# A change to a kernel

A Trainium2 kernel in raw Bass. Each change is traced through the code before it is run; then its result is given, and at the end why.

## The inputs

From the reference program:

~~~python
kernel_name = 'mk_adaln_d2_jaxref_r8_3ce3ea'
~~~

The reference program's inputs, by name, type and shape:

~~~text
L0_attn_x: float32 [16, 256, 128]
L0_attn_Wq: float32 [128, 128]
L0_attn_bq: float32 [128]
L0_attn_Wk: float32 [128, 128]
L0_attn_bk: float32 [128]
L0_attn_Wv: float32 [128, 128]
L0_attn_bv: float32 [128]
L0_attn_Wpos: float32 [128, 128]
L0_attn_Wout: float32 [128, 128]
L0_attn_bout: float32 [128]
L0_attn_u_bias: float32 [16, 8]
L0_attn_v_bias: float32 [16, 8]
L0_attn_ln_gamma: float32 [128]
L0_attn_ln_beta: float32 [128]
L0_ffn_router_w: float32 [8, 128]
L0_ffn_w_gate: float32 [8, 256, 128]
L0_ffn_w_up: float32 [8, 256, 128]
L0_ffn_w_down: float32 [8, 128, 256]
L0_c: float32 [16, 128]
L0_wmod: float32 [128, 768]
L1_attn_wq: float32 [128, 128]
L1_attn_bq: float32 [128]
L1_attn_wk: float32 [128, 128]
L1_attn_bk: float32 [128]
L1_attn_wv: float32 [128, 128]
L1_attn_bv: float32 [128]
L1_attn_wo: float32 [128, 128]
L1_attn_bo: float32 [128]
L1_ffn_w_gate: float32 [352, 128]
L1_ffn_w_up: float32 [352, 128]
L1_ffn_w_down: float32 [128, 352]
L1_c: float32 [16, 128]
L1_wmod: float32 [128, 768]
~~~

## The kernel

This version passes the check below. Parts that the changes do not touch are left out, as marked.

~~~python
import itertools
from contextlib import ExitStack
import numpy as np
import concourse.bass as bass
from concourse import mybir
F32 = mybir.dt.float32
F16 = mybir.dt.float16
I32 = mybir.dt.int32
ALU = mybir.AluOpType
ACT = mybir.ActivationFunctionType
AX_X = mybir.AxisListType.X
B, T, D = 16, 256, 128
H, DH = 16, 8
N = B * T
# ... lines 15 to 19 left out
NPOS = 2 * T - 1
ND = D + H
SCALE = float(DH) ** -0.5
C_POS, C_BD, C_ID, C_OWN, C_TOT = 0, 512, 640, 768, 784
WS = 64.0
VW = DH + 1
# ... lines 26 to 28 left out
def shape_constants():
    c = np.zeros((128, C_TOT), np.float32)
    pos = np.arange(T, dtype=np.float32)[:, None]
    div = np.exp(np.arange(0, D, 2, dtype=np.float32) * np.float32(-np.log(10000.0) / D))
    ang = (pos * div).astype(np.float32)
    near = np.stack([np.sin(ang), np.cos(ang)], -1).reshape(T, D)
    far = np.stack([np.sin(-ang), np.cos(-ang)], -1).reshape(T, D)
    c[:, C_POS:C_POS + NPOS] = np.concatenate([near[::-1], far[1:]], 0).T
    r = np.arange(128)
    c[:, C_BD:C_BD + 128] = (r[:, None] // DH == r[None, :] // DH)
    c[:, C_ID:C_ID + 128] = np.eye(128)
    own = r[:, None] % 64 // 8
    c[:, C_OWN:C_OWN + 8] = own == np.arange(8)
    c[:, C_OWN + 8:C_OWN + 16] = 7 - own == np.arange(8)
# ... lines 43 to 45 left out
        self.eng, self.sem, self.n, self.base = eng, sem, 0, 0
# ... lines 47 to 52 left out
        self.eng, self.sem, self.n = eng, sem, 0
# ... lines 54 to 58 left out
def adaln_program(nc, a, out):
    consts = nc.inline_tensor(shape_constants(), name="shape_constants").ap()
    khi_d = nc.dram_tensor("keys_high", [128, N], F16, kind="Internal").ap()
    k4_d = nc.dram_tensor("keys_strips", [H, 4, 3, DH, 1024], F16, kind="Internal").ap()
    qv_d = nc.dram_tensor("queries_position", [H, 2, DH, N], F16, kind="Internal").ap()
    qu_d = nc.dram_tensor("queries_content", [H, 2, DH, N], F16, kind="Internal").ap()
    qvb_d = nc.dram_tensor("queries_position_batched", [128, N], F16, kind="Internal").ap()
    pos_d = nc.dram_tensor("positions_split", [H, 3, DH, 512], F16, kind="Internal").ap()
# ... lines 67 to 71 left out
    def sem(name):
        return outer.enter_context(nc.semaphore(name))
    with outer:
# ... lines 75 to 84 left out
        YY = sb("YY", [128, 4 * N], F16, outer)
# ... lines 86 to 89 left out
        YP, YC = ([YY[:, (2 * i + j) * N // 2:(2 * i + j + 1) * N // 2] for j in range(2)] for i in range(2))
# ... lines 91 to 94 left out
        YPD, YCD = ([YY[:, 2 * N + T * (2 * i + j):2 * N + T * (2 * i + j + 1)] for j in range(2)] for i in range(2))
# ... lines 96 to 109 left out
        KC = [sb(f"KC{j}", [128, 4, T], F16, at) for j in range(2)]
        TB = [sb(f"TB{j}", [128, 320], F16, at) for j in range(2)]
        TM = [sb(f"TM{j}", [128, 288], F16, at) for j in range(2)]
        KM = [sb(f"KM{j}", [128, T], F16, at) for j in range(2)]
        V = sb("V", [128, B * 2 * H * VW + 32], F32, at)
        MX = [sb(f"MX{j}", [128, 32], F32, at) for j in range(2)]
        OWN = sb("OWN", [128, 16], F16, at)
# ... lines 117 to 121 left out
        NAT = [REG[:, 2048 * j:2048 * j + 2048].bitcast(F16) for j in range(6)]
# ... lines 123 to 179 left out
        ld_con, ld_pos, ld_w, ld_col = (sem(s) for s in ("ld_con", "ld_pos", "ld_w", "ld_col"))
        ld_x = [sem(f"ld_x{q}") for q in range(4)]
        ld_c = sem("ld_c")
        ld_mod = [sem(f"ld_mod{l}") for l in range(2)]
        dve, pool, act_s, pe_s = sem("dve_step"), sem("pool_step"), sem("act_step"), sem("pe_step")
        khi_first, k_first, khi_out, k_out, qvb_out, qv_out, qu_out, pos_out, ones_set, w_low, hb_done, hi_done, x_high, f_round, l_tr, l_ev, root_done, centred, scale_done, mod_ready, bias_done, o_mul, l_mul = (sem(s) for s in ("khi_first", "k_first", "khi_out", "k_out", "qvb_out", "qv_out", "qu_out", "pos_out", "ones_set", "w_low", "hb_done", "hi_done", "x_high", "f_round", "l_tr", "l_ev", "root_done", "centred", "scale_done", "mod_ready", "bias_done", "o_mul", "l_mul"))
        weights_ready, cmbt, acc_free, moe_added, loop_dve = (sem(s) for s in (
            "weights_ready", "cmbt", "acc_free", "moe_added", "loop_dve"))
        h_even, h_odd, gate_dve, norm_dve, lg_read = (sem(s) for s in ("h_even", "h_odd", "gate_dve", "norm_dve", "lg_read"))
        loop_per = [0]
        pre_ready, gap_ready, l_kkm, f_xt, f_q = (sem(s) for s in ("pre_ready", "gap_ready", "l_kkm", "f_xt", "f_q"))
        pe_prep, prep_done = sem("pe_prep"), sem("prep_done")
        h_ready, t_done, t_evac = sem("h_ready"), sem("t_done"), sem("t_evac")
        var_ready, rstd_ready = sem("var_ready"), sem("rstd_ready")
        proj, high_done, stage, v_mm, v_done = (sem(s) for s in ("proj", "high_done", "stage", "v_mm", "v_done"))
        zeroed = sem("zeroed")
        x_in = [sem(f"x_in{p}") for p in range(2)]
        y_in = [sem(f"y_in{p}") for p in range(2)]
        max_mm, max_done, neg_ready = (sem(s) for s in ("max_mm", "max_done", "neg_ready"))
        neg_in = [sem(f"neg_in{i}") for i in range(2)]
        st_mm, exp_done, pv_mm, ev_done = (sem(s) for s in ("st_mm", "exp_done", "pv_mm", "ev_done"))
        den_out, den_in, rec_ready, rec_out, rec_in, norm_done, num_out = (sem(s) for s in (
            "den_out", "den_in", "rec_ready", "rec_out", "rec_in", "norm_done", "num_out"))
        t_den_out, t_den_in, t_rec_out, t_rec_in, t_norm, t_num_out = (sem(s) for s in (
            "t_den_out", "t_den_in", "t_rec_out", "t_rec_in", "t_norm", "t_num_out"))
        o_in, o_mm, o_add = sem("o_in"), sem("o_mm"), sem("o_add")
        ld_moe, ld_l1, ld_ff = (sem(s) for s in ("ld_moe", "ld_l1", "ld_ff"))
        m_tr, m_ev, lg_mm, cmb = sem("m_tr"), sem("m_ev"), sem("lg_mm"), sem("cmb")
        gu_mm, sg_done, h_done, y_mm, acc_done = (sem(s) for s in ("gu_mm", "sg_done", "h_done", "y_mm", "acc_done"))
        l_q, l_ex, l_qd, l_kv, l_kvd, l_kk, l_kkd = (sem(s) for s in (
            "l_q", "l_ex", "l_qd", "l_kv", "l_kvd", "l_kk", "l_kkd"))
        l_nd, l_ndd, l_o, l_od = (sem(s) for s in ("l_nd", "l_ndd", "l_o", "l_od"))
        f_w, f_tr, f_ev, f_gu, f_sg, f_h, f_ht, f_hv, f_y, f_out = (sem(s) for s in (
            "f_w", "f_tr", "f_ev", "f_gu", "f_sg", "f_h", "f_ht", "f_hv", "f_y", "f_out"))
        f_ye, f_yg, x_round, f_xtr, f_wround = (sem(s) for s in ("f_ye", "f_yg", "x_round", "f_xtr", "f_wround"))
        stored = sem("stored")
        y_dense = [sem(f"y_dense{p}") for p in range(2)]
        y_wide = [sem(f"y_wide{p}") for p in range(2)]
        qvb_first, qu_first = sem("qvb_first"), sem("qu_first")
        l_feat, stored_last = sem("l_feat"), sem("stored_last")
        t_evac_dve, batched, content_first = sem("t_evac_dve"), sem("batched"), sem("content_first")
        block = outer.enter_context(nc.Block())
        x_tok = a["L0_attn_x"].rearrange("b (n l) d -> l b n d", l=IL)
        out_tok = out.rearrange("b (n l) d -> l b n d", l=IL)
        def projection(c):
            kind, chunk = (1, c) if c < 6 else (0, c - 6) if c < 14 else (1, c - 8) if c < 16 else (2, c - 16)
            return kind, chunk, banks[c if c < 4 else (0, 1, 4, 5, 2, 3)[(c - 4) % 6]]
        def natural(c, part):
            kind, chunk, bank = projection(c)
            to = NAT[2 * kind + part][:, 512 * chunk:512 * chunk + 512]
            if kind == 1:
                return to.rearrange("p (i b) -> p i b", b=B), bank.rearrange("p (b i) -> p i b", b=B)
            return to, bank
        NORMS = ((1, 0), (1, 1), (1, 2), (2, 0), (1, 3), (2, 1), (2, 2), (2, 3))
        def turn(norm, q):
            return NORMS.index((norm, q)) + 1 if norm < 3 else 8 + 4 * (norm - 3) + q + 1
        FEATURES = [("q", c) for c in range(6)] + [("k", u) for u in range(8)] + [("q", 6), ("q", 7)] + [("k", u) for u in range(8, 16)]
        def feature(kind, n):
            return FEATURES.index((kind, n))
        PARTS = (0, 1, 0)
        X_FIRST, X_LOADS = (16 * (12 + 12 + 2), 16 * (12 + 2)), 16 * (8 + 8 + 2)
        Y_LOADS, Y_DENSE = 16 * 3, 16 * 2
        def batch_pair(chunk):
            b = 8 * (chunk % 2) + chunk // 2
# ... lines 244 to 250 stand in the diff
        def value_bank(c):
            return banks[(6, 7, 4, 5, 6, 7, 0, 1)[c]]
        def maximum_banks(h, g):
            return 2 if h == 0 and g % 2 else 4
        @block.sync
        def _(sp):
            sp.dma_start(CON[:, C_BD:], consts[:, C_BD:]).then_inc(ld_con, 16)
            for l in range(2):
                sp.dma_start(CTR[0:16, l, :], a[f"L{l}_c"]).then_inc(ld_c, 16)
            def quarter(q):
                for l in range(IL):
                    sp.dma_start(R2[B * l:B * (l + 1), 8 * q:8 * q + 8, :], x_tok[l][:, 8 * q:8 * q + 8]).then_inc(ld_x[q], 16)
            sp.dma_start(WMOD[0], a["L0_wmod"]).then_inc(ld_mod[0], 16)
            quarter(0)
            quarter(1)
            sp.dma_start(WMOD[1], a["L1_wmod"]).then_inc(ld_mod[1], 16)
            quarter(2)
            for i, w in enumerate(("Wq", "Wk", "Wv", "Wpos", "Wout")):
                sp.dma_start(WN[:, i, :], a["L0_attn_" + w]).then_inc(ld_w, 16)
            quarter(3)
            for i, v in enumerate(("bq", "bk", "u_bias", "v_bias", "ln_gamma", "ln_beta")):
                src = a["L0_attn_" + v]
                src = src.rearrange("(p o) -> p o", o=1) if len(src.shape) == 1 else \
                    src.rearrange("h (d o) -> (h d) o", o=1)
                sp.dma_start(COL[:, i:i + 1], src).then_inc(ld_col, 16)
            sp.dma_start(CON[:, :C_BD], consts[:, :C_BD]).then_inc(ld_pos, 16)
            for dst, v in ((BVR, "bv"), (BOUT, "bout")):
                sp.dma_start(dst[:, :], a["L0_attn_" + v].partition_broadcast(128)).then_inc(ld_col, 16)
            def positions(h):
                p = h % 2
                src = pos_d[h]
                window = bass.AP(src.tensor, src.offset, [[64, 4], [512, 3 * DH], [1, 319]])
                sp.dma_start(TB[p][0:96, 0:319], window).then_inc(x_in[p], 16)
            def maximum_positions(h):
                p = h % 2
                src = pos_d[h, 0]
                window = bass.AP(src.tensor, src.offset, [[32, 8], [512, DH], [1, 287]])
                for half in range(2):
                    sp.dma_start(TM[p][64 * half:64 * half + 64, 0:287], window).then_inc(y_in[p], 16)
            def key_operands(h):
                sp.dma_start(KC[h % 2][0:96, :, :].rearrange("p c j -> p (c j)"),
                             k4_d[h].rearrange("w k d x -> (w k d) x")).then_inc(x_in[h % 2], 16)
            def maximum_keys(h):
                sp.dma_start(KM[h % 2][:, :], khi_d[DH * h:DH * h + DH, :].rearrange("d (n j) -> n d j", n=B))\
                    .then_inc(y_in[h % 2], 16)
            def first_position_queries(h, strips):
                p, rows = h % 2, slice(DH * h, DH * h + DH)
                for j in strips:
                    cols = slice(1024 * (3 - j), 1024 * (3 - j) + 1024)
                    for k, part in enumerate(PARTS):
                        to = 24 * j + 8 * k
                        sp.dma_start(XP[p][to:to + 8, cols], NAT[NAT_QV + part][rows, cols]).then_inc(x_in[p], 16)
            def score_queries(h):
                p = h % 2
                both, high = qv_d[h].rearrange("k d x -> (k d) x"), qv_d[h, 0]
                for j in range(4):
                    cols = slice(1024 * (3 - j), 1024 * (3 - j) + 1024)
                    sp.dma_start(XP[p][24 * j:24 * j + 16, cols], both[:, cols]).then_inc(x_in[p], 16)
                    sp.dma_start(XP[p][24 * j + 16:24 * j + 24, cols], high[:, cols]).then_inc(x_in[p], 16)
                both, high = qu_d[h].rearrange("k d x -> (k d) x"), qu_d[h, 0]
                for w in range(4):
                    cols = slice(1024 * w, 1024 * w + 1024)
                    sp.dma_start(XC[p][24 * w:24 * w + 16, cols], both[:, cols]).then_inc(x_in[p], 16)
                    sp.dma_start(XC[p][24 * w + 16:24 * w + 24, cols], high[:, cols]).then_inc(x_in[p], 16)
            sp.wait_ge(prep_done, 4)
            for k, part in enumerate((0, 0, 1)):
                sp.dma_start(pos_d[:, k, :, 0:NPOS], PT[:, part, 0:NPOS]).then_inc(pos_out, 16)
            sp.wait_ge(pos_out, 48)
            def dense_position_queries(h):
                sp.dma_start(YPD[h % 2], qvb_d[DH * h:DH * h + DH, :].rearrange("d (k x) -> k d x", x=T)).then_inc(y_dense[h % 2], 16)
            def dense_content_queries(h):
                sp.dma_start(YCD[h % 2], qu_d[h, 0].rearrange("d (n t) -> n d t", n=B)).then_inc(y_dense[h % 2], 16)
            first = slice(0, FIRST * DH)
            sp.wait_ge(zeroed, 8)
            for h in range(2):
                positions(h)
                maximum_positions(h)
            sp.wait_ge(high_done, 14)
            sp.dma_start(khi_d[first, :], NAT[NAT_K][first, :]).then_inc(khi_first, 16)
            sp.wait_ge(stage, 14)
            for h in range(2):
                for k, part in enumerate((0, 0, 1)):
                    sp.dma_start(k4_d[h, :, k].rearrange("w d x -> d w x"),
                                 NAT[NAT_K + part][DH * h:DH * h + DH, :].rearrange("p (w x) -> p w x", w=4)).then_inc(k_first, 16)
            sp.wait_ge(batched, 8)
            sp.dma_start(qvb_d[first, :], NQB[first, :]).then_inc(qvb_first, 16)
            sp.wait_ge(khi_first, 16)
            maximum_keys(0)
            sp.wait_ge(k_first, 16 * 6)
            key_operands(0)
            sp.wait_ge(qvb_first, 16)
            dense_position_queries(0)
            sp.wait_ge(stage, 16)
            first_position_queries(0, range(2))
            sp.wait_ge(qu_first, 16)
            dense_content_queries(0)
            first_position_queries(0, range(2, 4))
            maximum_keys(1)
            dense_position_queries(1)
            dense_content_queries(1)
            key_operands(1)
            sp.wait_ge(y_wide[0], 8)
            dense_position_queries(2)
            dense_content_queries(2)
            first_position_queries(1, range(4))
            sp.wait_ge(max_mm, 8)
            maximum_positions(2)
            maximum_keys(2)
            for h in range(1, H):
                if h == 1:
# ... lines 361 to 382 left out
            for i, w in enumerate(("wq", "wk", "wv", "wo")):
# ... lines 384 to 391 left out
            sp.dma_start(den_d[p].rearrange("(g x) -> g x", g=4), EV[p][DH:128:32, :]).then_inc(t_den_out, 16)
# ... lines 393 to 404 left out
            for g in range(4):
                sp.dma_start(R1[DH * h:DH * h + DH, :].rearrange("p (c g x) -> p c g x", c=4, g=4)[:, :, g],
                             EV[p][32 * g:32 * g + DH, :].rearrange("p (c x) -> p c x", c=4)).then_inc(t_num_out, 16)
            sp.wait_ge(zeroed, 9)
            for k, w in enumerate(("gate", "up")):
# ... lines 410 to 428 left out
        def _(gp):
# ... lines 430 to 440 left out
                gp.tensor_tensor(LN[:, 2, tiles], LN[:, 1, tiles], LN[:, 5, tiles], ALU.pow).then_inc(root_done, 1)
                gp.wait_ge(root_done, turn(n, q))
                gp.tensor_tensor(LN[:, 3, tiles], LN[:, 0, tiles], LN[:, 2, tiles], ALU.mult).then_inc(rstd_ready, 1)
            def residual_bias(bias, gate, x, done):
                gp.tensor_tensor(bias, bias, gate, ALU.mult).then_inc(bias_done, 1)
                gp.wait_ge(bias_done, done)
                for c in range(8):
                    t = x[:, 4 * c:4 * c + 4, :]
                    last = gp.tensor_tensor(t, t, bias.unsqueeze(1).to_broadcast([128, 4, D]), ALU.add)
                last.then_inc(bias_done, 1)
                gp.wait_ge(bias_done, done + 1)
            def residual(products, x, tmp, done):
                for c in range(8):
                    gp.wait_ge(products, c + 1)
                    gp.tensor_tensor(R2[:, 4 * c:4 * c + 4, :], tmp[c % 2].rearrange("p (n d) -> p n d", n=4),
                                     x[:, 4 * c:4 * c + 4, :], ALU.add).then_inc(done, 1)
            for n, q in NORMS:
                quarter_root(n, q)
            gp.memset(V[:, :], 1.0).then_inc(ones_set, 1)
            def batched_queries(c):
                chunk = projection(c)[1]
                gp.wait_ge(high_done, c + 1)
                for r in range(2):
                    last = gp.tensor_copy(
                        NQB[:, 2048 * r + 256 * (7 - chunk):2048 * r + 256 * (8 - chunk)].rearrange("p (w c i) -> p w c i", w=2, c=4),
                        NAT[NAT_QV][:, 512 * chunk:512 * chunk + 512].rearrange("p (i c w) -> p w c i", c=4, w=4)[:, 2 * r:2 * r + 2])
                last.then_inc(batched, 1)
            for c in (*range(6), 14, 15):
                batched_queries(c)
            rest = slice(FIRST * DH, 128)
            gp.wait_ge(khi_first, 16)
            gp.wait_ge(k_first, 16 * 6)
            gp.dma_start(khi_d[rest, :], NAT[NAT_K][rest, :]).then_inc(khi_out, 16)
            for k, part in enumerate((0, 0, 1)):
                for w in range(4):
                    gp.dma_start(k4_d[2:H, w, k], NAT[NAT_K + part][2 * DH:128, 1024 * w:1024 * w + 1024]).then_inc(k_out, 16)
# ... lines 477 to 482 stand in the diff
                    gp.dma_start(XC[1][to:to + 8, 1024 * w:1024 * w + 1024],
                                 NAT[NAT_QU + part][DH:2 * DH, 1024 * w:1024 * w + 1024]).then_inc(content_first, 16)
            for part, h in ((0, FIRST), (1, 2)):
                gp.dma_start(qu_d[h:H, part], NAT[NAT_QU + part][DH * h:128, :]).then_inc(qu_out, 16)
            gp.dma_start(qvb_d[rest, :], NQB[rest, :]).then_inc(qvb_out, 16)
            gp.wait_ge(mod_ready, 1)
            gp.wait_ge(h_ready, 8)
            gp.wait_ge(ld_col, 128)
            residual_bias(BOUT[:, :], MOD[0][:, 2, :], R2, 1)
            def sums_to_dram(h):
                gp.wait_ge(ev_done, h + 1)
                gp.dma_start(den_d[h % 2].rearrange("(g x) -> g x", g=4), EV[h % 2][DH:128:32, :]).then_inc(den_out, 16)
                gp.wait_ge(den_out, 16 * (h + 1))
                gp.dma_start(RC[h % 2][:, :], den_d[h % 2].rearrange("(p x) -> p x", p=128)).then_inc(den_in, 16)
            def normalise(h):
                p = h % 2
                gp.wait_ge(rec_ready, h + 1)
                gp.dma_start(rec_d[p].rearrange("(p x) -> p x", p=128), RC[p][:, :]).then_inc(rec_out, 16)
                gp.wait_ge(rec_out, 16 * (h + 1))
                for g in range(4):
                    gp.dma_start(RB[p][32 * g:32 * g + 32, :],
                                 rec_d[p, 1024 * g:1024 * g + 1024].partition_broadcast(32)).then_inc(rec_in, 16)
                gp.wait_ge(rec_in, 64 * (h + 1))
                gp.tensor_tensor(EV[p], EV[p], RB[p], ALU.mult).then_inc(norm_done, 1)
                gp.wait_ge(norm_done, h + 1)
                for g in range(4):
                    gp.dma_start(R1[DH * h:DH * h + DH, :].rearrange("p (c g x) -> p c g x", c=4, g=4)[:, :, g],
                                 EV[p][32 * g:32 * g + DH, :].rearrange("p (c x) -> p c x", c=4)).then_inc(num_out, 16)
            for h in range(H - 1):
                sums_to_dram(h)
                normalise(h)
            gp.wait_ge(max_mm, 8 * H)
            gp.memset(FN, 0.0).then_inc(zeroed, 1)
            for q in range(4):
                for c in (2 * q, 2 * q + 1):
                    gp.wait_ge(o_mul, c + 1)
# ... lines 519 to 525 left out
            def add_experts(tc):
                gp.wait_ge(acc_done, 8 * tc + 10)
                gp.tensor_tensor(ACC2[:, :, :], ACC[:, :, :], MOD[0][:, 5, :].unsqueeze(1).to_broadcast([128, 4, D]),
# ... lines 529 to 543 left out
            for tc in range(8):
                for e in range(E):
                    low_hidden(tc, 2 * e + 1)
                    if tc == 0:
                        if e == 0:
                            gap_exponential(0)
                        elif e == 1:
                            combine_weights(0)
                    elif e == 1:
                        add_experts(tc - 1)
                        combine_weights(tc)
                    elif e == 2:
# ... lines 556 to 573 left out
            def scale_input(q):
                k = slice(BLOCKS * q, BLOCKS * (q + 1))
                gp.wait_ge(x_round, q + 1)
                gp.tensor_tensor(XQ[:, :, :].rearrange("p n (k s) -> p (n k) s", s=16)[:, k],
                                 QS[0][:, :].rearrange("p (k s) -> p k s", s=16)[:, k],
                                 AM[2][:, k].unsqueeze(2).to_broadcast([128, BLOCKS, 16]), ALU.mult).then_inc(h_ready, 2)
            def scale_hidden(m):
# ... lines 581 to 584 left out
                gp.tensor_tensor(q, pair_buffers[v][0][:, 0:blocks],
                                 pair_buffers[v][4][:, 0:blocks].unsqueeze(2).to_broadcast([128, blocks, 16]), ALU.mult).then_inc(f_q, 1)
            def output(m):
# ... lines 588 to 590 left out
                gp.tensor_tensor(y, y, MOD[1][:, 5, :].unsqueeze(1).to_broadcast([128, n, D]), ALU.mult).then_inc(f_yg, 1)
# ... lines 592 to 611 left out
        def _(act):
# ... lines 613 to 625 left out
                    A(BY_BATCH[:, :, 32 * c:32 * c + 32], banks[4 + c % 2].rearrange("p (i b) -> p b i", b=B), ACT.Identity,
                      bias=COL[:, 5:6], scale=COL[:, 4:5]).then_inc(t_evac, 1)
            def projected(c):
                kind, chunk, bank = projection(c)
                act.wait_ge(proj, c + 1)
                A(*natural(c, 0), ACT.Identity, bias=VEC3[:, kind:kind + 1]).then_inc(high_done, 1)
            for q in range(3):
                act.wait_ge(ld_x[q], 128)
                centre_quarter(1, q, R2, centred)
            centre_quarter(2, 0, HN, h_ready)
            act.wait_ge(ld_x[3], 128)
            centre_quarter(1, 3, R2, centred)
            act.wait_ge(ld_col, 128)
            transposed_quarter(0)
            centre_quarter(2, 1, HN, h_ready)
            projected(0)
            projected(1)
            transposed_quarter(1)
            centre_quarter(2, 2, HN, h_ready)
            centre_quarter(2, 3, HN, h_ready)
            for c in range(2, 24):
                projected(c)
            def shift_row(n, half):
                act.wait_ge(neg_ready, 2 * n + half + 1)
                row = XC[n % 2][96:97, :].rearrange("p (r m c t a) -> p r c t m a", r=2, m=64, c=2, t=2)
                for r in range(2):
                    for c in range(2):
                        act.dma_start(row[:, r, c, half], NEG[half][64 * c:64 * c + 64, 8 * r:8 * r + 8]).then_inc(neg_in[half], 16)
            def first_content_queries(h):
                p, rows = h % 2, slice(DH * h, DH * h + DH)
                for w in range(4):
                    for k, part in enumerate(PARTS):
                        to = 24 * w + 8 * k
                        act.dma_start(XC[p][to:to + 8, 1024 * w:1024 * w + 1024],
                                      NAT[NAT_QU + part][rows, 1024 * w:1024 * w + 1024]).then_inc(x_in[p], 16)
            def widened(h, pieces):
                p = h % 2
                for piece in pieces:
                    j = piece % 8
                    if piece == 0:
                        act.wait_ge(y_dense[p], Y_DENSE * (h // 2 + 1))
                        act.wait_ge(max_mm, 8 * (h - 1))
                    if piece < 8:
                        to, queries = YP[p][:, :].rearrange("p (n s a) -> p s n a", n=8, s=8)[:, j], \
                            YPD[p].rearrange("p (n a) -> p n a", n=8)
                    else:
                        to, queries = YC[p][:, T * j:T * j + T], YCD[p]
                    last = A(to, queries, ACT.Copy, scale=CON[:, C_OWN + 8 - 8 * (piece // 8) + j:C_OWN + 9 - 8 * (piece // 8) + j])
                    if piece % 2:
                        last.then_inc(y_wide[p], 1)
            act.wait_ge(high_done, 24)
            act.dma_start(qu_d[0:FIRST, 0], NAT[NAT_QU][0:FIRST * DH, :]).then_inc(qu_first, 16)
            act.wait_ge(zeroed, 8)
            act.wait_ge(stage, 24)
            first_content_queries(0)
            shift_row(0, 0)
            shift_row(0, 1)
            for h in range(H):
                for u in range(8):
                    jt, up = u // 4, u % 4
                    act.wait_ge(st_mm, 8 * h + u + 1)
                    if up == 0 and h:
                        act.wait_ge(pv_mm, 2 * h + jt - 1)
                    elif u == 0:
                        act.wait_ge(khi_out, 16)
                        act.wait_ge(k_out, 16 * 12)
                    elif u == 4:
                        act.wait_ge(qv_out, 32)
                        act.wait_ge(x_in[1], X_FIRST[1])
                    A(P[jt][:, 1024 * up:1024 * up + 1024].rearrange("p (k x) -> p k x", k=2), ST[u % 2], ACT.Exp).then_inc(exp_done, 1)
                    if u < 5 and h + 2 < H:
                        widened(h + 2, range((0, 4, 7, 10, 13)[u], (4, 7, 10, 13, 16)[u]))
                    if u in (3, 6) and h + 1 < H:
                        shift_row(h + 1, (u - 3) // 3)
            for c in range(12):
                act.wait_ge(m_tr, c + 1)
                w, k4 = c // 4, slice(4 * (c % 4), 4 * (c % 4) + 4)
                t = banks[4 + c % 2][:, :].rearrange("p (w i) -> p w i", w=4)
                A(W2[w][:, 0, k4, :], t, ACT.Copy, scale=WS).then_inc(m_ev, 1)
            act.wait_ge(m_tr, 13)
            A(RT2[:, 0, :], banks[4][:, 0:E], ACT.Copy, scale=WS).then_inc(m_ev, 1)
# ... lines 707 to 736 left out
            def beside(tc, k):
                if tc == 0 and 4 <= k < 8:
                    centre_tiles(3, HN1, range(24 + 2 * (k - 4), 26 + 2 * (k - 4)))
                elif tc == 0 and k in (11, 12):
                    expert_input(k - 7)
                elif tc == 1 and k in (2, 3):
                    expert_input(k + 4)
                elif tc == 4 and k in (6, 10):
                    feed_weights(k // 4 - 1)
                elif tc in (3, 5, 7):
# ... lines 747 to 749 left out
                    elif k in (13, 15):
# ... lines 751 to 848 left out
        def _(pe):
# ... lines 850 to 864 left out
            def transposes(c):
                pe.wait_ge(h_ready, c + 1)
                if c >= 6:
                    pe.wait_ge(t_evac_dve, c - 5)
                elif c >= 2:
# ... lines 870 to 873 left out
            def project(c):
# ... lines 875 to 877 left out
                elif c >= 8:
# ... lines 879 to 895 left out
            for c in (4, 5):
                pe.wait_ge(t_evac_dve, c - 3)
                project(c)
            pe.wait_ge(t_evac_dve, 4)
# ... lines 900 to 902 left out
            for c in range(8):
                if c in (2, 3):
                    pe.wait_ge(stage, 20)
                elif c in (4, 5):
                    pe.wait_ge(v_done, c - 3)
                elif c >= 6:
# ... lines 909 to 915 left out
            def maximum_scores(h, g):
                p, n, bank = h % 2, 8 * h + g, maximum_banks(h, g)
                if g == 0:
                    pe.wait_ge(y_in[p], Y_LOADS * (h // 2 + 1))
                    pe.wait_ge(y_wide[p], 8 * (h // 2 + 1))
                if h:
                    pe.wait_ge(max_done, n)
                elif g >= 2:
                    pe.wait_ge(max_done, g - 1)
                yp = YP[p][:, :].rearrange("p (m a) -> p a m", a=32)
                yc = YC[p][:, :].rearrange("p (m a) -> p a m", a=32)
                for i in range(2):
                    tiles = [(slice(64 * r, 64 * r + 64), 16 * c + 2 * g + i, banks[bank + r][64 * c:64 * c + 64, T * i:T * i + T])
                             for r in range(2) for c in range(2)]
                    for rows, a, o in tiles:
                        mm(o, yp[rows, a], TM[p][rows, 31 - a:31 - a + T], start=True, stop=False)
# ... lines 932 to 934 left out
            def scores(h, k):
                p, g = h % 2, 8 * h + k // 2
                jt, bank = k // 8, BANKS[k % 8]
                if k == 0:
# ... lines 939 to 942 left out
                    elif h == 1:
                        pe.wait_ge(content_first, 16 * 12)
                elif h == 0 and k == 2:
                    pe.wait_ge(max_done, 8)
                elif k == 4:
# ... lines 948 to 964 left out
            def context_part(h, jt, half):
                if half == 0:
# ... lines 967 to 969 left out
                    elif jt == 0:
# ... lines 971 to 1021 left out
            def linear_transposes(c):
# ... lines 1023 to 1025 left out
                elif c >= 2:
# ... lines 1027 to 1075 left out
            def beside(tc, k):
                if tc == 0 and k in (10, 11):
                    expert_transposes(k - 6)
                elif tc == 1 and k == 1:
                    expert_transposes(6)
                    expert_transposes(7)
                elif tc == 1 and k == 8:
                    logits(1)
                elif tc == 4 and k in (2, 8):
                    feed_transposes(k // 8)
                elif tc in (3, 5, 7) and k in (12, 14):
# ... lines 1087 to 1092 left out
            for tc in range(8):
                for k in range(16):
                    experts_up(tc, k)
                    if k % 2 == 0:
# ... lines 1097 to 1100 left out
                        elif tc:
# ... lines 1102 to 1107 left out
            def queries(c):
# ... lines 1109 to 1130 left out
            for c in range(6):
                queries(c)
# ... lines 1133 to 1138 left out
            queries(6)
            queries(7)
# ... lines 1141 to 1231 left out
        def _(ve):
            TT, TS, STT = nc.vector.tensor_tensor, nc.vector.tensor_scalar, nc.vector.scalar_tensor_tensor
# ... lines 1234 to 1236 left out
            def statistics(src, tiles):
# ... lines 1238 to 1242 left out
                TT(t, me, mo, ALU.subtract)
                TT(mean, me, mo, ALU.add)
                step(TT(var, STAT[:, tiles, 2], STAT[:, tiles, 5], ALU.add))
                TS(mean, mean, -0.5, None, ALU.mult)
                step(TT(t, t, t, ALU.mult))
# ... lines 1248 to 1250 left out
            def quarter_statistics(q, done, count):
# ... lines 1252 to 1263 left out
                TT(t, me, mo, ALU.subtract)
                TT(mean, me, mo, ALU.add)
                norm(TT(var, STAT[:, tiles, 2], STAT[:, tiles, 5], ALU.add))
# ... lines 1267 to 1269 left out
                norm(TT(t, t, t, ALU.mult))
# ... lines 1271 to 1277 left out
            def quarter_modulated(order, q, dst, scale, shift, ready=h_ready):
                for c in (2 * q, 2 * q + 1):
                    t = dst[:, 4 * c:4 * c + 4, :]
                    ve.wait_ge(centred, 8 * order + c + 1)
                    norm(TT(t, t, scale.unsqueeze(1).to_broadcast([128, 4, D]), ALU.mult))
                    yield
                for c in (2 * q, 2 * q + 1):
                    t = dst[:, 4 * c:4 * c + 4, :]
                    norm.wait()
                    TT(t, t, shift.unsqueeze(1).to_broadcast([128, 4, D]), ALU.add).then_inc(ready, 1)
                    yield
            def quantised(x, m, s, am, chain, done):
                inv = am[1].unsqueeze(2).to_broadcast(list(x.shape))
# ... lines 1291 to 1310 left out
            def feed_weights():
                ve.wait_ge(ld_ff, 80)
                for part, (lo, nb) in enumerate(((0, 48), (768, FF // 16))):
# ... lines 1314 to 1319 left out
                    TT(w, t[0], WAM[2][:, 0:nb].unsqueeze(2).to_broadcast([128, nb, 16]), ALU.mult).then_inc(f_w, 1)
# ... lines 1321 to 1324 left out
            def modulated(q):
                scale, shift = (MOD[0][:, m, :].unsqueeze(1).to_broadcast([128, 4, D]) for m in (1, 0))
                for c in (2 * q, 2 * q + 1):
                    t = HN[:, 4 * c:4 * c + 4, :]
                    ve.wait_ge(centred, c + 1)
                    last = TT(t, t, scale, ALU.mult)
                step(last)
                for c in (2 * q, 2 * q + 1):
                    t = HN[:, 4 * c:4 * c + 4, :]
                    last = TT(t, t, shift, ALU.add)
# ... lines 1335 to 1350 left out
            step(nc.vector.tensor_copy(OWN[:, :], CON[:, C_OWN:C_OWN + 16]))
            ve.wait_ge(act_s, 2)
            for l in range(2):
                last = nc.vector.tensor_copy(CTR[:, l, 16:128].rearrange("p (r b) -> p r b", b=16),
                                             CTR[:, l, 0:16].unsqueeze(1).to_broadcast([128, 7, 16]))
# ... lines 1356 to 1367 left out
            step(TT(VEC3[:, 1:2], COL[:, 0:1], COL[:, 3:4], ALU.add))
            step(TT(VEC3[:, 2:3], COL[:, 0:1], COL[:, 2:3], ALU.add))
# ... lines 1370 to 1381 left out
            def transposed(c):
                ve.wait_ge(t_done, c + 1)
                TS(BY_BATCH[:, :, 32 * c:32 * c + 32], banks[4 + c % 2].rearrange("p (i b) -> p b i", b=B),
                   COL[:, 4:5], COL[:, 5:6], ALU.mult, ALU.add).then_inc(t_evac_dve, 1)
# ... lines 1386 to 1391 left out
            def values(c):
                ve.wait_ge(v_mm, c + 1)
                TT(VB[:, 2 * c:2 * c + 2, :, :, 0:DH], value_bank(c).rearrange("p (b j h e) -> p b j h e", b=2, j=2, e=DH),
                   BVR[:, :].rearrange("p (h e) -> p h e", e=DH).unsqueeze(1).unsqueeze(1).to_broadcast([128, 2, 2, H, DH]),
                   ALU.add).then_inc(v_done, 1)
            low_parts(0)
            low_parts(1)
            transposed(4)
            transposed(5)
            ve.wait_ge(pe_prep, 5)
            step(nc.vector.tensor_copy(PT[:, 0, 0:NPOS], banks[7][:, 0:NPOS]))
            step(TT(PT[:, 1, 0:NPOS], banks[7][:, 0:NPOS], PT[:, 0, 0:NPOS], ALU.subtract))
            ve.sem_inc(prep_done, 1)
            transposed(6)
            transposed(7)
            for c in range(2, 24):
                low_parts(c)
            def maximum(h, g):
                bank = maximum_banks(h, g)
                ve.wait_ge(max_mm, 8 * h + g + 1)
                nc.vector.tensor_reduce(MX[h % 2][:, :].rearrange("p (r a) -> p r a", r=2)[:, :, 2 * g:2 * g + 2],
                                        PS[:, bank:bank + 2, :].rearrange("p r (i j) -> p r i j", i=2), AX_X, ALU.max)\
                    .then_inc(max_done, 1)
            def negate(h, half):
                ve.wait_ge(max_done, 8 * h + 4 * half + 4)
                if h:
                    ve.wait_ge(neg_in[half], 64 * h)
                TS(NEG[half][:, :].rearrange("p (r a) -> p r a", r=2),
                   MX[h % 2][:, :].rearrange("p (r a) -> p r a", r=2)[:, :, 8 * half:8 * half + 8],
                   -1.0, None, ALU.mult).then_inc(neg_ready, 1)
            def evacuate_context(h):
                ve.wait_ge(pv_mm, 2 * h + 2)
                if h >= 2:
                    ve.wait_ge(num_out, 64 * (h - 1))
                elif h == 0:
                    ve.wait_ge(qu_out, 32)
                nc.vector.tensor_copy(EV[h % 2].rearrange("p (c x) -> p c x", c=4), PV).then_inc(ev_done, 1)
# ... lines 1429 to 1448 stand in the diff
                    negate(h, g // 4)
# ... lines 1450 to 1461 stand in the diff
                    values(6)
# ... lines 1463 to 1473 stand in the diff
                        gates(1)
                    for follows, head, g in bursts(h):
                        if follows == k:
                            burst(head, g)
                    if h and k == 3:
                        evacuate_context(h - 1)
                    if h and k == 11:
                        inverse_sums(h - 1)
            def weights_low(chunks):
                for c in chunks:
                    ve.wait_ge(m_ev, c + 1)
                    w, k4 = c // 4, slice(4 * (c % 4), 4 * (c % 4) + 4)
                    t = banks[4 + c % 2][:, :].rearrange("p (w i) -> p w i", w=4)
                    STT(W2[w][:, 1, k4, :], t, WS, W2[w][:, 0, k4, :], ALU.mult, ALU.subtract).then_inc(w_low, 1)
            p_end = (H - 1) % 2
            evacuate_context(H - 1)
            weights_low(range(4))
            ve.wait_ge(t_den_in, 16)
            nc.vector.reciprocal(RC[p_end][:, :], RC[p_end][:, :]).then_inc(rec_ready, 1)
            weights_low(range(4, 8))
            ve.wait_ge(t_rec_in, 64)
            TT(EV[p_end], EV[p_end], RB[p_end], ALU.mult).then_inc(t_norm, 1)
            weights_low(range(8, 12))
            ve.wait_ge(m_ev, 13)
            STT(RT2[:, 1, :], banks[4][:, 0:E], WS, RT2[:, 0, :], ALU.mult, ALU.subtract).then_inc(w_low, 1)
            def gate_projection(c, bank, gate, tmp, product, added):
                if c >= 2:
                    ve.wait_ge(added, c - 1)
                TT(tmp.rearrange("p (n d) -> p n d", n=4), bank.rearrange("p (n d) -> p n d", n=4),
                   gate.unsqueeze(1).to_broadcast([128, 4, D]), ALU.mult).then_inc(product, 1)
            def attention_gate(c):
                ve.wait_ge(o_mm, c + 1)
                gate_projection(c, banks[2 + c % 2], MOD[0][:, 2, :], TMP[c % 2], o_mul, o_add)
            def expert_low(c):
                cols = slice(512 * c, 512 * c + 512)
                ve.wait_ge(t_evac, 4 + c + 1)
                TT(XH[:, 1, cols], banks[6 + c % 2], XH[:, 0, cols], ALU.subtract).then_inc(x_high, 1)
            gate = Later(ve, gate_dve)
            def gating(half):
# ... lines 1513 to 1525 left out
                for onehot, best, place in ((l1, top, rank), (l3, gap, rank2)):
# ... lines 1527 to 1532 left out
                    gate(TT(onehot, l0, best.to_broadcast(wide), ALU.is_ge))
                    yield
                    gate.wait()
                    gate(TT(l2, onehot, rank_of, ALU.mult))
# ... lines 1537 to 1541 left out
                    gate(TT(onehot, l2, place.to_broadcast(wide), ALU.is_equal))
# ... lines 1543 to 1548 left out
                TT(gap, gap, top, ALU.subtract).then_inc(gap_ready, 1)
# ... lines 1550 to 1557 left out
                gate(TT(gap, gap, total, ALU.mult))
                gate(TT(l1, l1, total.to_broadcast(wide), ALU.mult))
                yield
                gate.wait()
                gate(TT(l3, l3, gap.to_broadcast(wide), ALU.mult))
                yield
                gate.wait()
                gate(TT(combine, l1, l3, ALU.add))
# ... lines 1566 to 1595 left out
            def beside(tc, k):
                if tc == 0:
# ... lines 1598 to 1603 left out
                    elif 6 <= k < 10:
                        next(third_norm)
                    elif k >= 12:
# ... lines 1607 to 1609 left out
                elif tc == 1 and k in (4, 5):
                    expert_low(k + 2)
                elif tc == 1 and k >= 6 or tc == 3 and k >= 10:
                    next(weights)
                elif tc == 2:
# ... lines 1615 to 1619 left out
                elif tc in (3, 5, 7) and 6 <= k < 10:
# ... lines 1621 to 1640 left out
            def low_hidden(tc, k):
                ve.wait_ge(hi_done, 16 * tc + k + 1)
                TT(HH[k % 4][:, 1, :], HB[k % 2][:, :], HH[k % 4][:, 0, :], ALU.subtract).then_inc(h_even, 1)
            for tc in range(8):
                for e in range(E):
# ... lines 1646 to 1652 left out
                    elif e == 1 and tc:
                        weigh(tc - 1, E - 1)
                    elif e == 3 and tc == 0:
                        weigh(tc, 0, True)
                        weigh(tc, 1)
                    elif e > 1 and (tc or e > 3):
# ... lines 1659 to 1669 left out
            def keys_values(u):
# ... lines 1671 to 1673 left out
                for s, dst in enumerate((KN[:, b, jt, :], VN[:, b, jt, 0:128])):
                    TT(dst, kv[:, :, s, :], BKV[:, 128 * s:128 * s + 128].unsqueeze(1).to_broadcast([128, 2, 128]),
# ... lines 1676 to 1681 left out
            def masked_products(b):
                ve.wait_ge(l_kkm, b + 1)
                TT(KVM[:, b, 0:D], banks[4 + b % 2][:, 0:128], blockdiag, ALU.mult).then_inc(l_kkd, 1)
                TS(KVM[:, b, D:], blockdiag[:, 0:D:DH], banks[4 + b % 2][:, 128:129], None, ALU.mult).then_inc(l_kkd, 1)
# ... lines 1686 to 1708 left out
            def quotients(c):
# ... lines 1710 to 1718 left out
                TT(CT[c % 2][:, :].rearrange("p (b j h e) -> p b j h e", b=2, j=2, e=DH),
                   nd[:, :, :, 0:D].rearrange("p b j (h e) -> p b j h e", e=DH),
                   z.unsqueeze(4).to_broadcast([128, 2, 2, H, DH]), ALU.mult).then_inc(l_ndd, 1)
# ... lines 1722 to 1736 left out
            def hidden(m):
# ... lines 1738 to 1741 left out
                elif m == 1:
                    ve.wait_ge(h_ready, 24 + 4)
                TT(HQ[v][:, 0:n, :], SGP[:, 0:n, :], gate_up[:, 0:n, 1], ALU.mult).then_inc(f_h, 1)
# ... lines 1745 to 1763 left out
            for piece in (feed_norm(0), feed_statistics(2), feed_input(0), feed_norm(1), feed_statistics(3), feed_input(1)):
                for _ in piece:
# ... lines 1766 to 1770 left out
_OUTS = [((B, T, D), "float32")]
# ... lines 1772 to 1787 left out
~~~

## The check

Each version is built for the chip and then run in the instruction-level simulator with its race detector on. The run must end, and the outputs must be finite and agree with the reference within bounds. A version can fail by a data race, a semaphore race, a deadlock, NaN or inf, wrong values, a read of memory that it has not written, or a refusal by the build. The simulator fills memory that was never written with NaN and refuses most reads of bytes that still belong to an earlier tile. The race detector takes semaphore waits and drains, with what follows from them, as order. Queue order serves between TensorE's matmuls and transposes, except in the row-tile case below; on another engine it does not order a compute instruction's write after an earlier compute instruction's read, whatever the distance. It also counts as data races, when nothing orders them, two engines on one PSUM bank and 32-partition quadrant, reads included; two matmuls from different row tiles of one tiling mode into one bank and quadrant; and two Pool instructions in which different Q7 cores both read or both write the same 16 partitions, the cores being counted from each operand's start partition. A wait on an engine's compute instruction covers its earlier compute instructions. Most reads of SBUF or PSUM bytes last written under another tensor's name are refused, padding included.

## Change 1, to the kernel above

~~~diff
--- before.py
+++ after.py
@@ -244,7 +244,7 @@
             return slice(b, b + 5, 4)
         def bursts(h):
             if h == 0:
-                slots = [(k, 1, g) for g, k in enumerate((0, 1, 3, 4, 6, 7, 9, 10))]
+                slots = [(k, 1, g) for g, k in enumerate((2, 3, 4, 5, 7, 8, 9, 10))]
             else:
                 slots = [(2 * g - 4, h + 1, g) for g in range(2, 8)]
             return [slot for slot in slots + [(12, h + 2, 0), (14, h + 2, 1)] if slot[1] < H]
@@ -477,6 +477,15 @@
             gp.wait_ge(x_in[0], X_FIRST[0])
             for part in range(2):
                 gp.dma_start(qv_d[2:H, part], NAT[NAT_QV + part][2 * DH:128, :]).then_inc(qv_out, 16)
+            gp.wait_ge(y_dense[1], Y_DENSE)
+            for j in range(0, 8, 2):
+                own = OWN[:, 8 + j:10 + j].unsqueeze(2).unsqueeze(3).to_broadcast([128, 2, 8, 32])
+                gp.tensor_tensor(YP[1][:, :].rearrange("p (n s a) -> p s n a", n=8, s=8)[:, j:j + 2],
+                                 YPD[1].rearrange("p (n a) -> p n a", n=8).unsqueeze(1).to_broadcast([128, 2, 8, 32]), own, ALU.mult)                    .then_inc(y_wide[1], 1)
+            for j in range(0, 8, 2):
+                gp.tensor_tensor(YC[1][:, :].rearrange("p (n t) -> p n t", n=8)[:, j:j + 2],
+                                 YCD[1].unsqueeze(1).to_broadcast([128, 2, T]),
+                                 OWN[:, j:j + 2].unsqueeze(2).to_broadcast([128, 2, T]), ALU.mult).then_inc(y_wide[1], 1)
             for w in range(4):
                 for k, part in enumerate(PARTS):
                     to = 24 * w + 8 * k
@@ -1429,20 +1438,21 @@
             def inverse_sums(h):
                 ve.wait_ge(den_in, 16 * (h + 1))
                 nc.vector.reciprocal(RC[h % 2][:, :], RC[h % 2][:, :]).then_inc(rec_ready, 1)
-            def widened(h, piece):
-                p = h % 2
+            def widened(piece):
                 if piece == 0:
-                    ve.wait_ge(y_dense[p], Y_DENSE)
+                    ve.wait_ge(y_dense[0], 16)
+                elif piece == 4:
+                    ve.wait_ge(y_dense[0], Y_DENSE)
                 j = 2 * (piece % 4)
                 if piece < 4:
-                    to = YP[p][:, :].rearrange("p (n s a) -> p s n a", n=8, s=8)[:, j:j + 2]
-                    queries = YPD[p].rearrange("p (n a) -> p n a", n=8).unsqueeze(1).to_broadcast([128, 2, 8, 32])
+                    to = YP[0][:, :].rearrange("p (n s a) -> p s n a", n=8, s=8)[:, j:j + 2]
+                    queries = YPD[0].rearrange("p (n a) -> p n a", n=8).unsqueeze(1).to_broadcast([128, 2, 8, 32])
                     own = OWN[:, 8 + j:10 + j].unsqueeze(2).unsqueeze(3).to_broadcast([128, 2, 8, 32])
                 else:
-                    to = YC[p][:, :].rearrange("p (n t) -> p n t", n=8)[:, j:j + 2]
-                    queries = YCD[p].unsqueeze(1).to_broadcast([128, 2, T])
+                    to = YC[0][:, :].rearrange("p (n t) -> p n t", n=8)[:, j:j + 2]
+                    queries = YCD[0].unsqueeze(1).to_broadcast([128, 2, T])
                     own = OWN[:, j:j + 2].unsqueeze(2).to_broadcast([128, 2, T])
-                TT(to, queries, own, ALU.mult).then_inc(y_wide[p], 1)
+                TT(to, queries, own, ALU.mult).then_inc(y_wide[0], 1)
             def burst(h, g):
                 maximum(h, g)
                 if g % 4 == 3:
@@ -1450,12 +1460,12 @@
             ve.wait_ge(ones_set, 1)
             values(0)
             values(1)
-            widened(0, 0)
-            widened(0, 1)
+            widened(0)
+            widened(1)
             values(2)
             values(3)
             for piece in range(2, 8):
-                widened(0, piece)
+                widened(piece)
             for g in range(8):
                 burst(0, g)
                 if g == 3:
@@ -1463,11 +1473,9 @@
                     values(7)
             values(4)
             values(5)
-            for piece in range(8):
-                widened(1, piece)
             for h in range(H):
                 for k in range(16):
-                    if h == 0 and k == 2:
+                    if h == 0 and k == 6:
                         gates(0)
                         ve.sem_inc(mod_ready, 1)
                     elif h == 1 and k == 11:
~~~

### Trace

1. The diff, in order.
   - `bursts(0)`: slots move from k = (0,1,3,4,6,7,9,10) to (2,3,4,5,7,8,9,10).
   - Pool queue: `wait_ge(y_dense[1], Y_DENSE)`, then four multiplies into `YP[1]` and four into `YC[1]`, reading `YPD[1]`, `YCD[1]` and `OWN`. Each increments `y_wide[1]`.
   - Vector `widened`: fixed to head 0. The single wait `Y_DENSE` on piece 0 becomes 16 on piece 0 and `Y_DENSE` on piece 4, both on `y_dense[0]`.
   - Calls lose the head argument, and the Vector loop `widened(1, piece)` goes.
   - `gates(0)` and the `mod_ready` increment move from k = 2 to k = 6.

2. Burst slots. Eight (k, g) pairs remain, g = 0..7 in rising order: first (2,1,0), middle (5,1,3), last (10,1,7). The appended (12,2,0) and (14,3−1=2,1) follow as before. k = 6 has no burst, so `gates(0)` sits between g = 3 at k = 5 and g = 4 at k = 7. `maximum(1,g)` waits `max_mm >= 8+g+1`. The matching issue loop on TensorE is left out. Nothing in the printed slots skips or repeats a g.

3. Pool operands. `YP[1]` is 2048 columns wide (N/2), seen as n=8, s=8, a=32. The slice `[:, j:j+2]` of `p s n a` is [128,2,8,32], and the query and `OWN` broadcasts have the same shape. j = 0, 2, 4, 6 cover all eight s. For `YC[1]`, n=8 and t=256, slices [128,2,256], also all eight. All operands are SBUF and start at partition 0, so each Q7 core reads and writes its own 16 partitions in every instruction. The eight outputs are disjoint, so no hazard arises between neighbouring multiplies. The legality question closes.

4. Does Pool see written inputs? `y_dense[1]` receives `dense_position_queries(1)` and `dense_content_queries(1)`, 16 each, 32 in total. `Y_DENSE = 16 * 2` is 32, so the wait needs both in full. `OWN` was written by Vector through `step(...)` before the low parts; `X_FIRST[0]` on `x_in[0]` includes transfers that follow `sp.wait_ge(stage, 16)` and Activation's `stage` 24. If the low parts drive `stage`, as their place suggests, that wait carries the `OWN` write to Pool. The `stage` increment itself is left out.

5. Can the Pool addition deadlock? SP issues the two head 1 dense transfers after `qu_first` 16, without waiting on Pool's multiplies. `qu_first` comes from Activation after `high_done` 24. Pool had already passed `x_in[0]`. PE waits `y_wide[1] >= 8` for head 1, and the eight Pool increments give exactly 8 ahead of Pool's `mod_ready` wait. Vector's delayed `mod_ready` at k = 6 needs bursts 0..3 of head 1, which need those same earlier Pool increments, not later ones. On the printed lines no cycle closes.

6. Other increments of `y_wide[1]`: Activation's `widened(3, …)` adds later ones, behind `max_wait` of `8 * (h - 1)` = 16 on `max_mm`. That name should read `max_mm`; the wait is `act.wait_ge(max_mm, 8 * (h - 1))`. Sixteen maxima finish only after PE has passed its head 1 wait of 8, so the two groups of increments do not mix there.

7. Now the split wait. The question is whether `ve.wait_ge(y_dense[0], 16)` means that the position transfer has landed. The increments to `y_dense[0]` on SP for head 0 are:
   - `dense_position_queries(0)`: `YPD[0] <- qvb_d`, `.then_inc(y_dense[0], 16)`;
   - `dense_content_queries(0)`: `YCD[0] <- qu_d`, `.then_inc(y_dense[0], 16)`.
   Between the two SP runs `sp.wait_ge(stage, 16)`, six first position transfers on `x_in[0]`, and `sp.wait_ge(qu_first, 16)`. None of these waits on `y_dense[0]`, and none follows from the completion of the position transfer: `stage` is a step of the projection pipeline and `qu_first` completes an Activation-queue store of `NAT[NAT_QU]` gated by `high_done` 24.

8. Could the Vector wait itself hold back the second transfer? `widened(0)` comes after the loop `low_parts(c)` to 23 and `values(0)`, `values(1)`. `qu_first` does not depend on `widened`, so the content transfer may be issued before, during or after the wait. Nothing makes the wait precede it.

9. Values on the semaphore: from 0, position contributes 16 increments from up to 16 DMA engines, and content another 16. With both in flight a value of 16 may be, for example, 10 from position and 6 from content. The Trainium skill's DMA page says that two DMAs in flight sharing one semaphore let a wait on 16·(k+1) pass before DMA k has landed, because the later one's early completions fill the count, and that one queue gives no FIFO completion. So the wait at 16 can be met by different increments. The former wait at 32 could be met only by both in full.

10. What is read behind that wait: piece 0 multiplies `YPD[0]` into `YP[0]`, all 128 partitions. With an ambiguous count those bytes may not have landed, so a data hazard goes along with the ambiguous wait. The first thing met is the wait itself, ahead of the read. The wait at piece 4 for 32 is unambiguous, but it comes after pieces 0 to 3 have read.

11. Remaining places. `dense_position_queries(2)` adds to `y_dense[0]` only after `y_wide[0] >= 8`, that is after all eight pieces, so it cannot mix with these waits. Removing the Vector head 1 loop also removes its wait on `y_dense[1]`; Pool now carries it, and Activation waits on its own for later heads. Where `YY` shares bytes with other buffers is left out.

12. Weighing. The Pool multiplies and the moved slots hold on the printed lines. The wait of 16 on a semaphore that two unordered transfers increment holds on no printed ordering, whatever the simulated timing. The forecast is a semaphore race at `ve.wait_ge(y_dense[0], 16)`; a data race on `YPD[0]` ranks behind it.

Verdict before the run: it fails with a semaphore race (chance of passing: 9 in 100).

### Result

The version failed with a semaphore race.

~~~text
SemaphoreRace: SP (I-140) increments semaphore 234:y_dense0 from 16 to 32 and is not ordered after DVE (I-13631)'s wait for it >= 16, which can be met by SP (I-131) (incremented it to 16) and also by this update: on hardware the wait may pass after either.
~~~

## Trying a fix

Steps 7 to 9 found it: DVE (I-13631) is the wait for 16 on `y_dense[0]`, SP (I-131) the position transfer and SP (I-140) the content transfer. The repair must order I-140 behind I-131's completion; an SP wait does so and keeps the early start.

~~~diff
--- before.py
+++ after.py
@@ -344,4 +344,5 @@
             first_position_queries(0, range(2))
             sp.wait_ge(qu_first, 16)
+            sp.wait_ge(y_dense[0], 16)
             dense_content_queries(0)
             first_position_queries(0, range(2, 4))
~~~

SP's wait can be met only by the position transfer, since the content transfer is issued behind it. The content increments then follow those that Vector's wait counts, so 16 has one meaning. The position transfer depends on nothing later, so no deadlock arises, and the counts stay 16 and 32. The remaining risk is a hidden fault in the Pool multiplies for head 1, if bytes of `YP[1]` or `YC[1]` have a left-out earlier user, or in the moved `gates(0)`. Chance of passing: 80 in 100.

The patched version passed the check.

The pass confirms that the second increment of `y_dense[0]` is now ordered; it was not run on a chip. The patch cures the fault. It gives up overlap: the content transfer and everything behind it on SP's queue wait for the position transfer to land. The try says that the repair must order I-140 behind I-131's completion, which is stricter than the rule: ordering I-140 after Vector's wait would also serve. So would a separate semaphore for head 0's position transfer, which would keep that overlap; Vector's wait at piece 4 and Activation's counts on `y_dense[0]` for every later even head would then have to drop by 16. The risks that the forecast named rested on left-out lines.

## Why change 1 failed

The rule for two DMAs on one semaphore is that an increment which a wait did not count must be ordered after the wait, or after the increments that it counted. The Trainium skill's DMA page gives the reason: two DMAs in flight on one semaphore can fill each other's count. Before the change, Vector's wait for 32 needed both transfers in full. By that page a chip could read `YPD[0]` before it has landed; no chip run shows it.

The trace in hindsight. The forecast before the first run was right. Steps 7 to 9 decided it.

One false name stands in step 6, "behind `max_wait`"; the code has `max_mm`, which the step itself corrects, and its count 8 * (3 - 1) = 16 is right. The recounts of six position transfers in step 7, 32 for both transfers in step 4 and eight Pool increments in step 5 hold.

Step 2 (TensorE's issue loop) and step 4 (the `stage` increments, "as their place suggests") rested on left-out lines. The patched version keeps the moved slots and the Pool multiplies and passes, so the checker accepts them together, though no run tested either alone. The data race on `YPD[0]` that step 12 ranked second does not show there either: the count of 16 now stands for the landed position transfer.

To carry over. When one wait for the total of several DMAs is split into a partial wait on the same semaphore, check that the later DMA's increment is ordered after the partial wait, or after the increments which that wait counts; if it is ordered after neither, the count does not name the transfer that landed.
